# A change to a kernel

A Trainium2 kernel in raw Bass. Each change is traced through the code before it is run; then its result is given, and at the end why.

## The inputs

From the reference program:

~~~python
kernel_name = 'mk_decoder_preln_d1_seqx_r4_1f12a7'
~~~

The reference program's inputs, by name, type and shape:

~~~text
x: float32 [4, 1024, 256]
ctx_1024: float32 [4, 77, 256]
itok_BxS_1_4095: int32 [4, 1024]
L0_attn_in_proj_w: float32 [1024, 256]
L0_attn_conv_w: float32 [512, 1, 4]
L0_attn_x_proj_w: float32 [96, 512]
L0_attn_dt_proj_w: float32 [512, 64]
L0_attn_dt_proj_b: float32 [512]
L0_attn_A_log: float32 [512, 16]
L0_attn_D: float32 [512]
L0_attn_out_proj_w: float32 [256, 512]
L0_xattn_Wq: float32 [256, 256]
L0_xattn_bq: float32 [256]
L0_xattn_Wk: float32 [256, 256]
L0_xattn_bk: float32 [256]
L0_xattn_Wv: float32 [256, 256]
L0_xattn_bv: float32 [256]
L0_xattn_Wo: float32 [256, 256]
L0_xattn_bo: float32 [256]
L0_ffn_gate_w: float32 [8, 256]
L0_ffn_gate_up_w: float32 [8, 2048, 256]
L0_ffn_down_w: float32 [8, 256, 1024]
~~~

## The kernel

This version passes the check below. Parts that the changes do not touch are left out, as marked.

~~~python
import numpy as np
import concourse.bass as bass
from concourse import mybir
from collections import namedtuple
from contextlib import ExitStack
F32, BF16, I32, U32 = mybir.dt.float32, mybir.dt.bfloat16, mybir.dt.int32, mybir.dt.uint32
ACT = mybir.ActivationFunctionType
ALU = mybir.AluOpType
AXX = mybir.AxisListType.X
P = 128
BANK = 512
EPS = 1e-5
# ... lines 13 to 16 left out
STEPS = PAIRS + SINGLES
# ... lines 18 to 21 left out
NSLOTS = 8 * 4096 + 2 * P * 40
# ... lines 23 to 73 left out
def offsets():
    found, at = {}, 0
    for name, width in STATE_MAP:
        found[name] = at
        at += width
    for under, names in [*ATTENTION_MAP.items(), *EXPERTS_MAP.items()]:
        at_name = found[under]
        for name, width in names:
            found[name] = at_name
# ... lines 83 to 95 stand in the diff
    N = a_log.shape[1]
    R = dtproj_w.shape[0]
    KD = DM // P
    KE = ED // P
    CT = BANK
    TI = CT // P
    HALVES = T // CT
    NCH = NB * HALVES
    STEPS = N * KE
    TOTAL = NCH * STEPS
    ONE_ROW, C0, B0 = R, R + 32, R + 32 + N
    A_RING, BXT, HC = 6, 3, 4
# ... lines 108 to 115 left out
    with ExitStack() as ctx:
        def sem(name):
            return ctx.enter_context(nc.semaphore(name))
# ... lines 119 to 133 left out
        xnT = place("m_xnT", [P, KD, CT])
# ... lines 135 to 151 left out
        ps = ctx.enter_context(nc.psum_tensor("m_ps", [P, 8, BANK], F32))
        parts = attention(sem, ident, ps)
        Y, BX, J = 0, 4, 6
# ... lines 155 to 159 left out
        xt_done, in_done, z_done = sem("m_xt_done"), sem("m_in_done"), sem("m_z_done")
        yt_done, xp_done, bt_done = sem("m_yt_done"), sem("m_xp_done"), sem("m_bt_done")
        dt_done, ut_done, out_done = sem("m_dt_done"), sem("m_ut_done"), sem("m_out_done")
        emptied = [sem("m_emptied0"), sem("m_emptied1")]
# ... lines 164 to 170 left out
        scan_done, hc_done, y_done, carried = sem("m_scan_done"), sem("m_hc_done"), sem("m_y_done"), sem("m_carried")
        d_done, gated = sem("m_d_done"), sem("m_gated")
        N_CONST = 16 * 9
        LN = 2 * TI + 2
        bank_of = {"XT": (0, 1), "IN": (0, 1, 0, 1), "YT": (0, 0, 0, 0), "Z": (1, 0, 1, 0), "XP": (1,),
# ... lines 176 to 213 left out
        nth, fills = {}, [0, 0]
        for h in range(0, NCH + 1):
            for kind, i in order:
                c = h - 1 if kind in ("YT", "OUT") else h if kind == "KV" else h + 1
                if 0 <= c < NCH and (kind != "KV" or h == NCH - 1):
                    nth[kind, c, i] = fills[bank_of[kind][i]]
                    fills[bank_of[kind][i]] += 1
        first_bank = {"XT": (J, J + 1), "IN": (Y, Y + 1, Y + 2, Y + 3), "Z": (J, J + 1, Y + 2, Y + 3), "XP": (Y,),
                      "BT": (Y + 1,), "DT": (J, J + 1, BX, BX + 1), "UT": (Y, J, J + 1, Y + 1)}
        first_emptied = {kind: sem(f"m_first_{kind.lower()}") for kind in first_bank}
        def bank(kind, c, i=0):
            return ps[:, J + bank_of[kind][i] if c or kind not in first_bank else first_bank[kind][i], :]
        def wait_emptied(eng, kind, c, i=0):
            if c == 0 and kind in first_bank:
                eng.wait_ge(first_emptied[kind], i + 1)
            else:
                eng.wait_ge(emptied[bank_of[kind][i]], nth[kind, c, i] + 1)
        def empties(ins, kind, c, i=0):
            ins.then_inc(first_emptied[kind] if c == 0 and kind in first_bank else emptied[bank_of[kind][i]], 1)
        def rows_of_pool(row):
            return row // N * len(POOL_STATES) + sum(n < row % N for n in POOL_STATES)
        def wait_bxT(eng, row):
            eng.wait_ge(bxT_ready, TI * (row - rows_of_pool(row)))
            if rows_of_pool(row):
                eng.wait_ge(bxT_made, TI * rows_of_pool(row))
        def slots(body, attend):
            for h in range(-2, NCH + 1):
                for s in range(STEPS):
# ... lines 242 to 248 stand in the diff
        def _(sp):
            sp.dma_start(x_in[:], xv[0]).then_inc(x_loaded, 16)
            sp.dma_start(ident[:], ident_c).then_inc(w_in_loaded, 16)
# ... lines 252 to 263 left out
            def load_c(h, g):
# ... lines 265 to 267 left out
                sp.dma_start(c_bc[:, g * G:(g + 1) * G, :],
                             src.unsqueeze(0).to_broadcast([P, G, CT])).then_inc(cb_loaded[g], 16)
            for h in range(-1, NCH + 1):
                has_p, has_e = h + 1 < NCH, h - 1 >= 0
                if h + 2 < NCH:
                    sp.wait_ge(xt_done, KD * (h + 2))
                    sp.dma_start(x_in[:], xv[h + 2]).then_inc(x_loaded, 16)
                if h == NCH - 1:
                    sp.wait_ge(z_done, TI * NCH)
                    sp.wait_ge(ut_done, KE * NCH)
                    sp.wait_ge(dt_done, KE * NCH)
                    sp.wait_ge(a_ready, STEPS * (NCH - 1))
                    wait_bxT(sp, N * (NCH - 1))
                    sp.wait_ge(x1_stored, 16 * 2)
                    parts.load_constants(sp)
# ... lines 283 to 286 left out
                if h == NCH:
                    sp.wait_ge(hc_done, TOTAL // 2)
                    sp.wait_ge(d_done, KE * NCH)
# ... lines 290 to 295 stand in the diff
                    sp.wait_ge(c_stored, 16 * (h + 2))
                    for g in range(NG - 1):
                        load_c(h, g)
# ... lines 299 to 304 left out
            sp.wait_ge(x1_stored, 16 * NCH)
            parts.keep_chunks(sp)
        @block.gpsimd
        def _(pool):
# ... lines 309 to 314 left out
            def tail_sums(c):
# ... lines 316 to 321 left out
                for k in range(1, TAIL):
# ... lines 323 to 327 left out
                    p.tensor_tensor(tail_sum[:, :, 0:some], tail_sum[:, :, 0:some], tail_tmp[:, :, 0:some],
                                    ALU.add).then_inc(tail_step, 1)
            def scale_u(k):
# ... lines 331 to 341 left out
                p.tensor_tensor(bxT[:, row % BXT, i, :], uT[c % 2][:, i, :],
                                bT[:, c % 2, i, n:n + 1].to_broadcast([P, ED]), ALU.mult).then_inc(bxT_made, 1)
            def pair(k):
# ... lines 345 to 348 left out
                pool.wait_ge(scan_done, s + 2)
# ... lines 350 to 353 left out
                p.tensor_tensor(hc_ring[:, k % HC, :, :], h_ring[:, n % 2, e:e + 2, :],
                                c_bc[:, n, :].unsqueeze(1).to_broadcast([P, 2, CT]), ALU.mult).then_inc(hc_done, 1)
            def normalise(c):
                pool.wait_ge(rstd_ready, c + 1)
                for i in range(TI):
                    p.tensor_scalar(x_in[:, i, :], x_in[:, i, :], nmean[:, i:i + 1], rstd[:, i:i + 1],
                                    ALU.add, ALU.mult).then_inc(xn_ready, 1)
# ... lines 361 to 371 left out
            def slot(h, s, at, has_p, has_s, has_e):
# ... lines 373 to 534 left out
        def _(dve):
# ... lines 536 to 553 left out
            def conv(c, e, k):
# ... lines 555 to 567 left out
                ins = v.scalar_tensor_tensor(out=xc[:, e, k:CT], in0=src[:, 0:CT - k], scalar=wconv[:, e, tap:tap + 1],
# ... lines 569 to 580 left out
            def spread(c):
# ... lines 582 to 584 left out
                v.tensor_scalar(rstd[:], mv[:, :, 1], EPS, None, ALU.add).then_inc(ln_step, 1)
# ... lines 586 to 615 left out
            def slot(h, s, at, has_p, has_s, has_e):
# ... lines 617 to 629 left out
                if has_e and s in GATE_AT:
                    dve.wait_ge(y_done, STEPS * h)
                    dve.wait_ge(z_silu, h)
                    for i in (0, 1) if s == GATE_AT[0] else (2, 3):
                        z = zT[(h - 1) % 2][:, i, :]
                        v.tensor_tensor(z, ps[:, Y + i, :], z, ALU.mult).then_inc(gated, 1)
                if has_p:
# ... lines 637 to 640 left out
                    for i in range(TI):
                        if s == Z_OUT_AT[i]:
                            if i == 0 and c >= 2:
                                dve.wait_ge(yt_done, KE * (c - 1))
# ... lines 645 to 650 left out
                if h == NCH - 1 and s in ANGLE_AT:
                    parts.angle(dve, ANGLE_AT.index(s))
                if h == NCH - 1:
                    for i in range(2, 4):
                        if s == KV_OUT_AT[i]:
                            wait_emptied(dve, "KV", h, i - 2)
                            empties(parts.fill_out_dve(dve, i, bank("KV", h, i)), "KV", h, i)
                if has_e:
                    for i in range(2):
                        if s == OUT_OUT_AT[i]:
                            dve.wait_ge(out_done, 2 * (h - 1) + i + 1)
                            dve.wait_ge(res_loaded, 16 * h)
# ... lines 663 to 669 stand in the diff
            def begin(kind, c, i=0):
                if (kind, c, i) in nth and nth[kind, c, i]:
                    pe.wait_ge(emptied[bank_of[kind][i]], nth[kind, c, i])
                return bank(kind, c, i)
            def turned(out, src, done):
                for i in range(TI):
                    last = t.transpose(out[:, i * P:(i + 1) * P], src(i), ident[:])
                last.then_inc(done, 1)
            def bx(k):
# ... lines 679 to 681 left out
                if k >= 2:
                    pe.wait_ge(scan_done, k - 1)
                turned(ps[:, BX + k % 2, :], lambda i: bxT[:, row % BXT, i, e * P:(e + 1) * P], bx_done)
            def y(k):
                c, n, e = k // STEPS, k % STEPS // KE, k % KE
                pe.wait_ge(hc_done, k // 2 + 1)
                for i in range(TI):
                    if n == 0 and e == 0 and c > 0:
                        pe.wait_ge(gated, TI * (c - 1) + i + 1)
                    last = t.matmul(ps[:, Y + i, e * P:(e + 1) * P], hc_ring[:, k // 2 % HC, e % 2, i * P:(i + 1) * P],
                                    ident[:], is_transpose=True, start=(n == 0 and e == 0), stop=(n == N - 1),
                                    skip_group_check=True)
                last.then_inc(y_done, 1)
            def d_term(c, e):
                if c == 0 and e == 0:
                    pe.wait_ge(diag_ready, KE)
                for i in range(TI):
                    last = t.matmul(ps[:, Y + i, e * P:(e + 1) * P], xc[:, e, i * P:(i + 1) * P], diag[:, e, :],
                                    start=False, stop=False, skip_group_check=True)
                last.then_inc(d_done, 1)
# ... lines 702 to 704 left out
            def project_x(c, e, k):
                if e == 0 and k == 0:
                    wait_emptied(pe, "XT", c, 0)
                    wait_emptied(pe, "XT", c, 1)
                out = begin("IN", c, e) if k == 0 else bank("IN", c, e)
                last = t.matmul(out, w_in[:, k, e * P:(e + 1) * P], xnT[:, k, :], start=(k == 0), stop=(k == KD - 1))
                if k == KD - 1:
                    last.then_inc(in_done, 1)
            def project_z(c, i, k):
                out = begin("Z", c, i) if k == 0 else bank("Z", c, i)
                last = t.matmul(out, xnT[:, k, i * P:(i + 1) * P], w_in[:, k, ED:2 * ED], start=(k == 0),
                                stop=(k == KD - 1))
                if k == KD - 1:
                    last.then_inc(z_done, 1)
            def project_xc(c, k):
# ... lines 720 to 725 left out
                last = t.matmul(bank("XP", c), w_x[:, k, :], xc[:, k, :], start=(k == 0), stop=(k == KE - 1))
                if k == KE - 1:
                    last.then_inc(xp_done, 1)
# ... lines 729 to 760 left out
            def slot(h, s, at, has_p, has_s, has_e):
# ... lines 762 to 814 left out
                if has_e:
                    for i in range(TI):
                        for k in range(KE):
                            if s == OUT_AT[i // 2] + 2 * (i % 2) + k // 2:
# ... lines 819 to 822 left out
                                last = t.matmul(bank("OUT", h - 1, i // 2)[:, i % 2 * DM:(i % 2 + 1) * DM],
                                                ygT[:, k, i * P:(i + 1) * P], w_out[:, k, :], start=(k == 0),
                                                stop=(k == KE - 1))
                                if i % 2 == 1 and k == KE - 1:
                                    last.then_inc(out_done, 1)
            pe.wait_ge(w_in_loaded, 32)
            turn = parts.pe_program(pe)
            def attend(g):
                if g == ATTEND_AT[0, 2][0]:
# ... lines 832 to 838 stand in the diff
            slots(slot, attend)
def attention_parts(nc, place, weights, sem, ident, ps, experts, x1, ctx_t, pos, wq, wk, wv, wo, bq, bk, bv, bo, head_mask_c, v_mask_c,
                    inv_freq_c, gate_w, rank_c, route_c, rec_c, blank_c, steps_c, x2, xn2, spare, slots, tables):
    NBR, T, DM = x1.shape
    M = ctx_t.shape[1] // NBR
    NH, HD, E = 16, 16, gate_w.shape[1]
    HP = NH // 2
    KD = DM // P
    CH = BANK
    TI = CH // P
    NC = NBR * T // CH
    CB = T // CH
    HM = HP // 2 * M
    SCALE = HD ** -0.5
    UNITS = v_mask_c.shape[1]
    ROWS = [min(P, HP * M - g * P) for g in range(UNITS)]
    TWO_PI = 2 * np.pi
# ... lines 856 to 858 left out
    ROUND = 1.5 * 2 ** 23
    PI_IN = 3.1415925
    CAP = NBR * T
    NT = NC * TI
    HT = 2 * TI
    TOTAL = HT * NC
    HALVES = 2 * NC
    FIRST = -2 * HT
    P_RING, T_RING = 3, 3
    START = -HT
# ... lines 869 to 871 left out
    X_RING = 5
    xa = [place(f"t_xa{n}", [P, TI, DM]) for n in range(X_RING)]
    wq_sb, wk_sb, wv_sb, wo_sb = (place(f"t_{n}", [P, KD, DM]) for n in ("wq", "wk", "wv", "wo"))
    bq_bc, bv_bc, bo_bc = (place(f"t_{n}", [P, DM]) for n in ("bq", "bv", "bo"))
    gw_sb, bk_col = place("t_gw", [P, KD, E]), place("t_bk", [P, KD])
    mask, inv_freq = place("t_mask", [P, HP]), place("t_inv_freq", [P, HD // 2])
    v_rows = place("t_v_rows", [P, NBR, DM])
    kT, ctx = place("t_kT", [P, KD, NBR * M]), place("t_ctx", [P, KD, NBR * M])
    k_blk, v_all = place("t_k_blk", [P, KD, NBR, HP * M]), place("t_v_all", [P, NBR, UNITS, DM])
    v_mask = place("t_v_mask", [P, UNITS, HP])
    pos_i, pos_f = place("t_pos_i", [P, NC * TI], I32), place("t_pos_f", [P, NC * TI])
    ang, turns, sin_t, cos_t, tmp_t = (place(f"t_trig{i}", [P, NC * TI, HD // 2]) for i in range(5))
# ... lines 884 to 887 left out
    xn, xnT = place("t_xn", [P, TI, DM]), place("t_xnT", [P, KD, CH])
    q_in, q_rot = place("t_q", [P, TI, DM]), place("t_q_rot", [P, TI, DM])
    rope_a, rope_b = place("t_rope_a", [P, TI, NH, HD // 2]), place("t_rope_b", [P, TI, NH, HD // 2])
# ... lines 891 to 907 left out
    eid, first = place("t_eid", [1, STEPS]), place("t_first", [1, STEPS])
    S_BANK, J_BANK, O_BANK, T_BANK = 0, 4, 5, 6
    angle_consts, k_consts, consts = sem("t_angle_consts"), sem("t_k_consts"), sem("t_consts")
    k_done, k_blocks = sem("t_k_done"), sem("t_k_blocks")
    v_done, v_masked = sem("t_v_done"), sem("t_v_masked")
    v_spread = [sem("t_v_spread0"), sem("t_v_spread1")]
    trig_step, sin_done = sem("t_trig_step"), sem("t_sin_done")
    x_loaded = sem("t_x_loaded")
    ln1, log1, rstd1_ready, xn_ready = sem("t_ln1"), sem("t_log1"), sem("t_rstd1_ready"), sem("t_xn_ready")
    ln2, log2, rstd2_ready, xn2_ready = sem("t_ln2"), sem("t_log2"), sem("t_rstd2_ready"), sem("t_xn2_ready")
# ... lines 918 to 924 stand in the diff
    tr_done, tr_evac, pv_done, o_evac = sem("t_tr_done"), sem("t_tr_evac"), sem("t_pv_done"), sem("t_o_evac")
    lg_kept, chosen, gap_ready, gap_exp = sem("t_lg_kept"), sem("t_chosen"), sem("t_gap_ready"), sem("t_gap_exp")
    rk_done, rstep, placed, scattered = sem("t_rk_done"), sem("t_rstep"), sem("t_placed"), [sem("t_scattered0"), sem("t_scattered1")]
# ... lines 928 to 931 left out
    for u in range(UNITS):
        filled = 0
        while filled < ROWS[u]:
            row = (u * P + filled) % M
            runs.append((u, filled, row, min(M - row, ROWS[u] - filled)))
            filled += runs[-1][-1]
    N_ANGLE, N_K, N_CONST = 16 * 2, 16 * (3 + KD), 16 * 12
    LN, ROPE = 2 * TI + 1, 6
    jobs_at = [[("XT", 0, 1), ("XT", 1, 1)], [("Q", 0, 1)], [("Q", 1, 1), ("NT", 0, -2)],
                [("NT", 1, -2), ("RK", 0, -3)], [("LG", 0, -2)], [], [("OUT", 0, -1), ("QT", 0, 1)],
                [("OUT", 1, -1), ("QT", 1, 1)]]
# ... lines 943 to 953 stand in the diff
        return c if (g - offset) % HT == 0 and 0 <= c < NC else None
    def units(g):
        half, at = g // TI, g % TI
        found = [(half - 2, 4)] if at == 0 else [(half - 1, 0), (half - 1, 1)] if at == 1 else [(half - 1, at)]
        return [(h, u) for h, u in found if 0 <= h < HALVES]
    def products(g):
        half, at = g // TI, g % TI
        found = [(half - 2, 3)] if at == 0 else [(half - 2, 4)] if at == 1 else \
            [(half - 1, 0), (half - 1, 1)] if at == 2 else [(half - 1, 2)]
        return [(h, u) for h, u in found if 0 <= h < HALVES]
# ... lines 964 to 967 left out
    def probs_of(g):
        return probs[:, g // TI % P_RING, g % TI, :].rearrange("p (h m) -> p h m", m=M)
    def scores_of(g):
        two = ps[:, S_BANK + 2 * (g % 2):S_BANK + 2 * (g % 2) + 2, 0:HM]
        return two.rearrange("p a (h m) -> p a h m", m=M)
    job_bank = ps[:, J_BANK, :]
# ... lines 974 to 976 left out
    def late_bank(kind, c, i=0):
        return ps[:, (J_BANK, T_BANK + 1)[LATE[kind, c, i][0]], :]
    def wait_late(eng, kind, c, i=0):
        b, n = LATE[kind, c, i]
        eng.wait_ge(late[b], n + 1)
    def late_emptied(ins, kind, c, i=0):
        ins.then_inc(late[LATE[kind, c, i][0]], 1)
# ... lines 984 to 987 left out
    def load_x(sp, c):
        if c:
            sp.wait_ge(x_loaded, 16 * c)
        sp.dma_start(xa[c % X_RING][:], x1c[c]).then_inc(x_loaded, 16)
    def load_constants(sp):
# ... lines 993 to 1007 left out
        sp.dma_start(slots.rearrange("(p j) d -> p (j d)", p=P), blank_c).then_inc(blanked, 16)
        load_x(sp, 1)
    def spread_values(sp):
# ... lines 1011 to 1013 left out
    def fills(i):
        return KD if i < KD else 2 * KD
    def fill(pe, i, j, bank):
        t = nc.tensor
        n = j % KD
        if i < KD:
            pe.wait_ge(k_consts, N_K)
            ins = t.matmul(bank[:, 0:NBR * M], wk_sb[:, n, i * P:(i + 1) * P], ctx[:, n, :], start=(n == 0), stop=(n == KD - 1))
            if j == fills(i) - 1:
                ins.then_inc(k_done, 1)
        else:
            pe.wait_ge(consts, N_CONST)
            half = j // KD
            b = 2 * (i - KD) + half
            ins = t.matmul(bank[0:M, half * DM:(half + 1) * DM], ctx[:, n, b * M:(b + 1) * M], wv_sb[:, n, :],
                           start=(n == 0), stop=(n == KD - 1))
            if j == fills(i) - 1:
                ins.then_inc(v_done, 1)
    def angle(dve, n):
# ... lines 1033 to 1038 left out
        if n == 0:
            ins = v.tensor_copy(pos_f[:], pos_i[:])
        if n == 1:
            ins = v.tensor_tensor(ang[:], pos_f[:].unsqueeze(2).to_broadcast(wide),
                                  inv_freq[:].unsqueeze(1).to_broadcast(wide), ALU.mult)
        if n == 2:
            ins = v.tensor_scalar(turns[:], ang[:], 1 / TWO_PI, ROUND, ALU.mult, ALU.add)
        if n == 3:
            ins = v.tensor_scalar(turns[:], turns[:], ROUND, None, ALU.subtract)
        if n in (4, 5, 6):
            ins = v.scalar_tensor_tensor(out=ang[:], in0=turns[:], scalar=-(C1, C2, C3)[n - 4], in1=ang[:],
                                         op0=ALU.mult, op1=ALU.add)
        if n == 7:
            ins = v.tensor_scalar(ang[:], ang[:], PI_IN, -PI_IN, ALU.min, ALU.max)
        if n == 8:
            ins = v.scalar_tensor_tensor(out=tmp_t[:], in0=ang[:], scalar=-1.0, in1=ang[:], op0=ALU.mult, op1=ALU.min)
        if n == 9:
            ins = v.tensor_scalar(tmp_t[:], tmp_t[:], np.pi / 2, None, ALU.add)
        ins.then_inc(trig_step, 1)
    def fill_out_act(act, c, bank):
        act.wait_ge(k_consts, N_K)
        act.wait_ge(k_done, c + 1)
        return nc.scalar.activation(kT[:, c, :], bank[:, 0:NBR * M], ACT.Identity, bias=bk_col[:, c:c + 1])
    def fill_out_dve(dve, i, bank):
        j = i - KD
        dve.wait_ge(consts, N_CONST)
        dve.wait_ge(v_done, j + 1)
# ... lines 1066 to 1074 stand in the diff
        def keep_x2(c):
            if c < NC - 1:
                wait_emptied(sp, "OUT", c, 1)
# ... lines 1078 to 1082 left out
            sp.dma_start(x2c[c], xa[c % X_RING][:]).then_inc(x2_stored, 16)
# ... lines 1084 to 1088 left out
        for c in range(NC - 2):
            keep_x2(c)
            keep_xn2(c)
            if c + X_RING < NC:
                sp.wait_ge(x2_stored, 16 * (c + 1))
                load_x(sp, c + X_RING)
        sp.wait_ge(tabled, 3)
        sp.wait_ge(qt_done, KD * NC)
# ... lines 1097 to 1104 left out
        sp.wait_ge(s_done, TOTAL)
# ... lines 1106 to 1112 left out
        sp.wait_ge(out_done, 2 * NC)
# ... lines 1114 to 1120 left out
        sp.wait_ge(x2_stored, 16 * NC)
        sp.wait_ge(xn2_kept, 16 * NC)
        sp.wait_ge(nt_done, KD * NC)
        weights.load_w1(sp, 3)
# ... lines 1125 to 1130 stand in the diff
            pool.wait_ge(v_spread[1 if b else 0], 16 * len(runs))
            n = ROWS[u]
            v = v_all[0:n, b, u, :].rearrange("p (a h d) -> p a h d", a=2, d=HD)
            tt(v, v, v_mask[0:n, u, :].unsqueeze(1).unsqueeze(3).to_broadcast([n, 2, HP, HD]),
               ALU.mult).then_inc(v_masked, 1)
        def mask_values(b):
            for u in range(UNITS):
                mask_value(b, u)
        def normalise(g):
# ... lines 1140 to 1150 stand in the diff
                wait_emptied(pool, "Q", c, 0)
            if k:
# ... lines 1153 to 1165 stand in the diff
                pool.wait_ge(placed, c + 1)
                if c == 0:
                    pool.wait_ge(blanked, 16 * 3)
            nc.gpsimd.indirect_dma_start(
                out=slots, out_offset=bass.IndirectOffsetOnAxis(ap=pos_u[:, c % 2, k, i:i + 1], axis=0),
                in_=rec[:, c * TI + i, k, :], in_offset=None).then_inc(scattered[c % 2], 16)
        steps_of = ex.pool(pool)
        def drain():
            normalise(TOTAL - 1)
            for n in range(TOTAL - SCATTER_AT - C5 * HT + HT, 2 * TI):
# ... lines 1176 to 1183 left out
            pool.wait_ge(placed, NC)
# ... lines 1185 to 1187 left out
            pool.wait_ge(x2_stored, 16 * NC)
            steps_of.rest(1)
        def slot(g):
            if g == TOTAL:
                return drain()
            c, q = g // HT, g % HT
            if g == START:
                nc.gpsimd.memset(zero_rows[:], 0.0).then_inc(zeroed, 1)
                pool.wait_ge(consts, N_CONST)
            if g == -2:
# ... lines 1198 to 1204 stand in the diff
            if 0 <= c < NC and q == 1:
                pool.wait_ge(xn_ready, TI * c + TI)
                tt(xa[c % X_RING][:], xa[c % X_RING][:], bo_bc[:].unsqueeze(1).to_broadcast([P, TI, DM]),
                   ALU.add).then_inc(bo_added, 1)
# ... lines 1209 to 1216 left out
            if g == TOTAL - 2:
# ... lines 1218 to 1220 left out
        return slot
    def act_program(act):
# ... lines 1223 to 1233 left out
        def exps(g):
            act.wait_ge(max_done, g + 1)
            half = g // TI
            if half >= P_RING and g % TI == 0:
                act.wait_ge(tr_done, UNITS * (half - P_RING) + UNITS)
            src, dst = scores_of(g), probs_of(g)
            for h in range(HP):
                last = a.activation(dst[:, h, :], src[:, h // (HP // 2), h % (HP // 2), :], ACT.Exp,
                                    bias=nmax[:, g % 2, h:h + 1])
            last.then_inc(exp_done, 1)
        def turned(h, u):
            k, n = UNITS * h + u, ROWS[u]
            act.wait_ge(tr_done, k + 1)
            if k >= T_RING:
                act.wait_ge(pv_done, k - T_RING + 1)
            a.activation(pT[0:n, k % T_RING, :], ps[0:n, T_BANK + k % 2, :], ACT.Copy).then_inc(tr_evac, 1)
        def head_out(h):
# ... lines 1251 to 1253 left out
            a.activation(oT[:, h // 2 % 2, h % 2, :], ps[:, O_BANK, :], ACT.Copy).then_inc(o_evac, 1)
        def angle_tables():
            act.wait_ge(trig_step, 8)
            a.activation(sin_t[:], ang[:], ACT.Sin).then_inc(sin_done, 1)
            act.wait_ge(trig_step, 10)
            a.activation(cos_t[:], tmp_t[:], ACT.Sin).then_inc(sin_done, 1)
# ... lines 1260 to 1274 left out
        def drain():
# ... lines 1276 to 1286 left out
            turned(L, 4)
# ... lines 1288 to 1305 left out
                steps_of.gate_up(1, g)
            steps_of.rest(2)
        def slot(g):
# ... lines 1309 to 1315 stand in the diff
            if 0 <= g < TOTAL:
                exps(g)
            for h, u in units(g):
                turned(h, u)
            for kind, k, i in jobs(g):
                if kind == "XT":
# ... lines 1322 to 1328 stand in the diff
                        act.wait_ge(s_done, HT * (k - 2) + HT)
                    a.activation(qT[:, k % 2, i, :], job_bank, ACT.Copy, scale=SCALE).then_inc(emptied, 1)
                if kind == "NT":
# ... lines 1332 to 1334 left out
                    a.activation(xn2T[:, i, :], job_bank, ACT.Copy).then_inc(emptied, 1)
# ... lines 1336 to 1338 left out
            if q == 0 and 0 <= c - 2 < NC:
                root(rstd2, ln2, log2, c - 2, rstd2_ready)
            if q == 1 and 0 <= c - 2 < NC:
                normed(c - 2)
            if q == 6 and 0 <= c + 2 < NC:
                root(rstd1, ln1, log1, c + 2, rstd1_ready)
# ... lines 1345 to 1356 stand in the diff
            for i in range(TI):
                dve.wait_ge(chain, LN * c + i + 1)
                v.bn_aggr(mv[:, i, :], st[:, i, :]).then_inc(chain, 1)
            dve.wait_ge(chain, LN * c + 2 * TI)
            v.tensor_scalar(rstd[:], mv[:, :, 1], EPS, None, ALU.add).then_inc(chain, 1)
        def apply(c, out, mv, rstd, rstd_ready, ready):
            dve.wait_ge(rstd_ready, c + 1)
            for i in range(TI):
                v.tensor_scalar(out[:, i, :], xa[c % X_RING][:, i, :], mv[:, i, 0:1], rstd[:, i:i + 1],
                                ALU.subtract, ALU.mult).then_inc(ready, 1)
# ... lines 1367 to 1384 left out
        def then(ins):
            done[0] += 1
            ins.then_inc(rstep, 1)
            dve.wait_ge(rstep, done[0])
        index, index_past, index_cap = (route[:, k * E:(k + 1) * E] for k in range(3))
# ... lines 1390 to 1396 left out
        def choose(c, part):
# ... lines 1398 to 1414 left out
            if part == 3:
                then(v.tensor_tensor(both[:], one[:, 0, :, :], one[:, 1, :, :], ALU.add))
                v.tensor_tensor_scan(upto[:].rearrange("p e i -> p (e i)"), segment,
                                     both[:].rearrange("p e i -> p (e i)"), 0.0, ALU.mult, ALU.add).then_inc(chosen, 1)
                v.tensor_tensor(gap[:, c % 2, :], best[:, 1, :], best[:, 0, :], ALU.subtract).then_inc(gap_ready, 1)
# ... lines 1420 to 1428 left out
        def place(c):
# ... lines 1430 to 1435 left out
            if c <= C5:
                v.sem_inc(emptied, 1)
# ... lines 1438 to 1454 left out
        def table(lo, hi):
            v.tensor_copy(tables[:, 0, lo:hi], eid[:, lo:hi]).then_inc(tabled, 1)
            v.tensor_copy(tables[:, 1, lo:hi], first[:, lo:hi]).then_inc(tabled, 1)
            v.tensor_scalar(tables[:, 2, lo:hi], eid[:, lo:hi], 16.0, 16.0, ALU.mult, ALU.add).then_inc(tabled, 1)
# ... lines 1459 to 1522 left out
        def projected(c, i):
            dve.wait_ge(out_done, 2 * c + i + 1)
            dve.wait_ge(bo_added, c + 1)
            x = xa[c % X_RING][:, 2 * i:2 * i + 2, :]
            late_emptied(v.tensor_tensor(x, late_bank("OUT", c, i).rearrange("p (i d) -> p i d", d=DM), x, ALU.add),
                         "OUT", c, i)
# ... lines 1529 to 1568 left out
        def slot(g):
            if g == TOTAL:
                return drain()
            c, q = g // HT, g % HT
            if g == START:
                dve.wait_ge(consts, N_CONST)
            if 0 <= g - 1 < TOTAL - 2:
                recip(g - 1)
            if 0 <= g + 1 < TOTAL:
                maxima(g + 1)
            if g >= TOTAL - 2:
                recip(g)
            for kind, k, i in jobs(g):
                if kind == "Q":
# ... lines 1583 to 1590 stand in the diff
                    x = xa[k % X_RING][:, 2 * i:2 * i + 2, :]
                    v.tensor_tensor(x, job_bank.rearrange("p (i d) -> p i d", d=DM), x, ALU.add).then_inc(emptied, 1)
                if kind == "LG":
# ... lines 1594 to 1601 stand in the diff
                if q == 3:
                    dve.wait_ge(x_loaded, 16 * (c + 3))
                if q in (3, 4):
# ... lines 1605 to 1608 left out
                if q == 7:
                    if c + 2:
                        dve.wait_ge(xt_done, KD * (c + 2))
                    apply(c + 2, xn, mv1, rstd1, rstd1_ready, xn_ready)
            if q == 7 and 0 <= c - 1 < NC:
# ... lines 1614 to 1622 left out
            if q == 0 and 0 <= c - 2 < NC:
                shift(c - 2, nmr2, mv2, rstd2, rstd2_ready, nmr2_ready)
        return slot
    def pe_program(pe):
        t = nc.tensor
        def turned(src, done, bank=job_bank):
            for i in range(TI):
                last = t.transpose(bank[:, i * P:(i + 1) * P], src(i), ident[:])
            last.then_inc(done, 1)
        def projected(i, src, w, done, bank=job_bank):
            for n in range(2):
                tile = 2 * i + n
                for m in range(KD):
                    last = t.matmul(bank[:, n * DM:(n + 1) * DM], src(m)[:, tile * P:(tile + 1) * P],
                                    w[:, m, :], start=(m == 0), stop=(m == KD - 1))
            last.then_inc(done, 1)
        def logits(bank):
            for j in range(TI):
                for m in range(KD):
                    last = t.matmul(bank[:, j * E:(j + 1) * E], xn2T[:, m, j * P:(j + 1) * P], gw_sb[:, m, :],
                                    start=(m == 0), stop=(m == KD - 1))
            last.then_inc(lg_done, 1)
        def ranks(c):
            pe.wait_ge(chosen, c + 1)
            bank, flat = rank_bank(c), upto[:].rearrange("p e i -> p (e i)")
            t.matmul(bank[:, 0:E * TI], rank_w[:, 1, :], flat, start=True, stop=False)
            t.matmul(bank[:, 0:E * TI], rank_w[:, 0, :], both[:].rearrange("p e i -> p (e i)"),
                     start=False, stop=True)
# ... lines 1651 to 1665 stand in the diff
                pe.wait_ge(o_evac, 2 * c + 2)
                projected(i, lambda m: oT[:, c % 2, m, :], wo_sb, out_done)
            if kind == "NT":
                pe.wait_ge(xn2_ready, TI * c + TI)
                turned(lambda j: xn2s[:, c % 2, j, i * P:(i + 1) * P], nt_done)
            if kind == "LG":
                wait_emptied(pe, "NT", c, 1)
                logits(job_bank)
            if kind == "RK":
                ranks(c)
        def scores(g):
# ... lines 1677 to 1681 left out
            for n in range(2):
                last = t.matmul(ps[:, S_BANK + 2 * (g % 2) + n, 0:HM], qT[:, c % 2, hf, i * P:(i + 1) * P],
                                k_blk[:, hf, c // CB, n * HM:(n + 1) * HM], start=True, stop=True)
            last.then_inc(s_done, 1)
        def turn(h, u):
            k, n = UNITS * h + u, ROWS[u]
            if u == 0:
                pe.wait_ge(norm_done, TI * h + TI)
            if k >= 2:
                pe.wait_ge(tr_evac, k - 1)
            for i in range(TI):
                last = t.transpose(ps[0:n, T_BANK + k % 2, i * P:(i + 1) * P],
                                   probs[:, h % P_RING, i, u * P:u * P + n], ident[:])
            last.then_inc(tr_done, 1)
# ... lines 1696 to 1706 left out
        def late_job(kind, c, i=0):
# ... lines 1708 to 1727 left out
        def drain():
# ... lines 1729 to 1738 left out
            pe.wait_ge(emptied, nth["RK", C5, 0])
# ... lines 1740 to 1764 left out
            for g in range(1, 4):
                steps_of.gate_up(1, g)
            steps_of.rest(2)
# ... lines 1768 to 1775 stand in the diff
                turn(h, u)
            todo = jobs(g)
            ahead = 1 if g < TOTAL else 0
            for kind, c, i in todo[:ahead]:
                job(kind, c, i)
            for h, u in products(g):
                times_v(h, u)
# ... lines 1783 to 1789 stand in the diff
    E, D, F2 = gate_up_w.shape
    KD, KF = D // P, F2 // 2 // P
    NSLOT = slots.shape[0]
# ... lines 1793 to 1807 left out
    def load_meta(sp, s):
        row = sp.value_load(tables[0:1, 1, s:s + 1], min_val=0, max_val=NSLOT - 2 * P)
        n, lo = len(tiles_of(s)), tiles_of(s)[0]
# ... lines 1811 to 1813 left out
def experts_parts(nc, place, sem, ident, weights, xn2, tables, out, ps, gu_at, y_at, x_at, tabled, exp_done, o_evac, late_j,
# ... lines 1815 to 1817 left out
    _, E, KF, D = w2.shape
    F = KF * P
    KD = D // P
    X_RING = 4
# ... lines 1822 to 1833 left out
    x_loaded = [sem(f"e_x_loaded{i}") for i in range(X_RING)]
# ... lines 1835 to 1859 left out
    def pool_program(pool):
        def gather(s):
            if s >= X_RING:
                pool.wait_ge(x_turned, s - X_RING + 1)
            pool.wait_ge(meta_loaded[s % M_RING], 16 * (s // M_RING + 1))
            lo, n = tiles_of(s)[0], len(tiles_of(s))
            nc.gpsimd.tensor_copy(who[:, lo:lo + n], meta[:, lo:lo + n, 0]).then_inc(who_ready, 1)
# ... lines 1867 to 1885 left out
    def act_program(act):
# ... lines 1887 to 1905 left out
    def dve_program(dve):
        def gate_up(s, g):
            k = first_group[s] + g
            dve.wait_ge(g_ready, k + 1)
            if s >= 2 and g == 0:
                dve.wait_ge(y_done, s - 1)
            n = chunks_of[s]
            nc.vector.tensor_tensor(h_out(s, g), gact[:, k % 2, :].rearrange("p (f t) -> p f t", f=n),
                                    gu_bank(s, g, 1).rearrange("p (f t) -> p f t", f=n),
                                    ALU.mult).then_inc(h_ready, 1)
        def down(s):
            dve.wait_ge(y_done, s + 1)
            if s >= 2:
                dve.wait_ge(added, 16 * (tiles_of(s - 2)[-1] + 1))
            for i, tile in enumerate(tiles_of(s)):
                last = nc.vector.tensor_scalar(y[:, s % 2, i, :], y_bank(s)[:, i * D:(i + 1) * D],
                                               meta[:, tile, 1:2], None, ALU.mult)
            last.then_inc(y_ready, 1)
        def rest(begin):
            for s in range(begin, STEPS):
                gate_up(s, 0)
                down(s - 1)
                for g in range(1, groups_of[s]):
                    gate_up(s, g)
            down(STEPS - 1)
        return Steps(None, gate_up, down, rest)
    def pe_program(pe):
        t = nc.tensor
        def turn_x(s):
# ... lines 1935 to 1942 left out
            for c in range(KD):
                for i in range(n):
                    last = t.transpose(x_bank(s)[:, (c * n + i) * P:(c * n + i + 1) * P],
# ... lines 1946 to 1994 left out
def decoder_layer(nc, a, out):
    NB, T, DM = a["x"].shape
# ... lines 1997 to 2001 left out
    x1 = nc.dram_tensor("x1", (NB, T, DM), F32).ap()
    xn2 = nc.dram_tensor("xn2", (NTOK + P, DM), F32).ap()
    slots = nc.dram_tensor("slots", (NSLOTS, 2), F32).ap()
    x2 = out[0:NTOK, :].rearrange("(b t) d -> b t d", b=NB)
    with ExitStack() as ctx:
        tables = ctx.enter_context(nc.sbuf_tensor("tables", [1, 3, STEPS], I32))
        start = -(-nc.sbuf_base // 32) * 32
        ctx.enter_context(nc.sbuf_tensor("arena", [P, ARENA], F32))
        def place(name, shape, dt=F32):
            return nc.alloc_sbuf_tensor_at(name, shape, dt, offset=start + 4 * MAP[name])
        def sem(name):
            return ctx.enter_context(nc.semaphore(name))
# ... lines 2014 to 2024 left out
def kernel(**inputs):
# ... lines 2026 to 2028 left out
    B, T, D = i["x"].shape
    ED, _, KC = i["L0_attn_conv_w"].shape
    N = i["L0_attn_A_log"].shape[1]
    E = i["L0_ffn_gate_w"].shape[0]
    HD = 16
# ... lines 2034 to 2038 left out
    M = i["ctx_1024"].shape[1]
# ... lines 2040 to 2069 left out
~~~

## The check

Each version is built for the chip and then run in the instruction-level simulator with its race detector on. The run must end, and the outputs must be finite and agree with the reference within bounds. A version can fail by a data race, a semaphore race, a deadlock, NaN or inf, wrong values, a read of memory that it has not written, or a refusal by the build. The simulator fills memory that was never written with NaN and refuses most reads of bytes that still belong to an earlier tile.

## Change 1, to the kernel above

~~~diff
--- before.py
+++ after.py
@@ -83,13 +83,14 @@
             at_name += width
     return found, at
 MAP, ARENA = offsets()
-ATTEND_AT = {(-1, 50): range(-16, -10), (-1, 60): (-10,), (0, 0): (-9,), (0, 2): (-8,), (0, 21): (-7,), (0, 22): (-6,),
-             (0, 23): (-5,), (0, 24): (-4,), (0, 51): (-3,), (0, 53): (-2,), (0, 55): (-1,)}
+ATTEND_AT = {(-1, 50): range(-16, -10), (-1, 60): (-10,), (0, 0): (-9,), (0, 2): (-8,), (0, 20): (-7, -6), (0, 23): (-5,),
+             (0, 24): (-4,), (0, 51): (-3, -2), (0, 52): (-1,), (0, 54): (0,), (0, 56): (1,)}
+FIRST_LEFT = 1 + max(g for found in ATTEND_AT.values() for g in found)
 Weights = namedtuple("Weights", "w1 w2 meta w1_loaded w2_loaded meta_loaded load_w1 load_w2 load_meta")
 Experts = namedtuple("Experts", "sp pool act dve pe")
 Steps = namedtuple("Steps", "turn_x gate_up down rest")
 PoolSteps = namedtuple("PoolSteps", "gather scatter rest")
-Parts = namedtuple("Parts", "load_constants spread_values fills fill angle fill_out_act fill_out_dve keep_chunks pool_program act_program dve_program pe_program first last")
+Parts = namedtuple("Parts", "load_constants spread_values load_more fills fill angle fill_out_act fill_out_dve keep_chunks pool_program act_program dve_program pe_program first last")
 def mamba_phase(nc, place, ident, x, in_w, conv_w, xproj_w, dtproj_w, dtproj_b, a_log, d_vec, out_w, ident_c, c_rows_dram, x1, attention):
     NB, T, DM = x.shape
     ED, KC = conv_w.shape
@@ -242,7 +243,7 @@
                     body(h, s, STEPS * h + s, 0 < h + 1 < NCH, 0 <= h < NCH, h - 1 >= 0)
                     for g in ATTEND_AT.get((h - NCH, s), ()):
                         attend(g)
-            for g in range(0, parts.last):
+            for g in range(FIRST_LEFT, parts.last):
                 attend(g)
         block = ctx.enter_context(nc.Block())
         @block.sync
@@ -290,6 +291,8 @@
                     wait_emptied(sp, "KV", NCH - 1, 2)
                     wait_emptied(sp, "KV", NCH - 1, 3)
                     parts.spread_values(sp)
+                    sp.wait_ge(yt_done, KE * NCH)
+                    parts.load_more(sp)
                 if has_p:
                     wait_emptied(sp, "XP", h + 1)
                     sp.dma_start(c_rows(h), xd_rows[C0:C0 + N, :]).then_inc(c_stored, 16)
@@ -663,7 +666,12 @@
                             r = x_res[:, 2 * i:2 * i + 2, :]
                             empties(v.tensor_tensor(r, bank("OUT", h - 1, i).rearrange("p (i d) -> p i d", d=DM), r,
                                                     ALU.add), "OUT", h - 1, i)
-            slots(slot, parts.dve_program(dve))
+            turn = parts.dve_program(dve)
+            def attend(g):
+                if g == ATTEND_AT[0, 2][0]:
+                    dve.wait_ge(scan_done, TOTAL)
+                turn(g)
+            slots(slot, attend)
         @block.tensor
         def _(pe):
             t = nc.tensor
@@ -832,7 +840,7 @@
                     pe.wait_ge(scan_done, TOTAL)
                 if g == -1:
                     pe.wait_ge(gated, TI * NCH)
-                if g == 0:
+                if g == FIRST_LEFT:
                     for n in range(2):
                         pe.wait_ge(emptied[n], fills[n])
                 turn(g)
@@ -918,7 +926,8 @@
     nmr2_ready = sem("t_nmr2_ready")
     xt_done, q_done, qt_done = sem("t_xt_done"), sem("t_q_done"), sem("t_qt_done")
     out_done, nt_done, lg_done = sem("t_out_done"), sem("t_nt_done"), sem("t_lg_done")
-    emptied = sem("t_emptied")
+    emptied, o_emptied = sem("t_emptied"), sem("t_o_emptied")
+    rope_first = sem("t_rope_first")
     rope_step, bo_added = sem("t_rope_step"), sem("t_bo_added")
     s_done, max_done, exp_done = sem("t_s_done"), sem("t_max_done"), sem("t_exp_done")
     sum_done, recip_done, norm_done = sem("t_sum_done"), sem("t_recip_done"), sem("t_norm_done")
@@ -943,11 +952,19 @@
     CHOOSE_AT, SHARE_AT, PLACE_AT, GAP_AT, SCATTER_AT = (22, 22, 24, 24), 26, 27, 25, 28
     def jobs(g):
         return [(kind, g // HT + ahead, i) for kind, i, ahead in jobs_at[g % HT] if 0 <= g // HT + ahead < NC]
-    nth = {job: n for n, job in enumerate(job for g in range(FIRST, TOTAL) for job in jobs(g))}
+    IN_O = (("XT", 0, 1), ("Q", 0, 1))
+    nth = {job: n for n, job in enumerate(job for g in range(FIRST, TOTAL) for job in jobs(g) if job not in IN_O)}
     C5, C6, C7 = NC - 3, NC - 2, NC - 1
     nth["RK", C5, 0] = len(nth)
     def wait_emptied(eng, kind, c, i=0):
-        eng.wait_ge(emptied, nth[kind, c, i] + 1)
+        if (kind, c, i) in IN_O:
+            eng.wait_ge(o_emptied, IN_O.index((kind, c, i)) + 1)
+        else:
+            eng.wait_ge(emptied, nth[kind, c, i] + 1)
+    def empties(ins, kind, c, i=0):
+        ins.then_inc(o_emptied if (kind, c, i) in IN_O else emptied, 1)
+    def bank_of(kind, c, i=0):
+        return ps[:, O_BANK if (kind, c, i) in IN_O else J_BANK, :]
     ROPE_AT = (3, 3, 4, 4, 5, 5)
     def chunk_at(g, offset):
         c = (g - offset) // HT
@@ -1066,9 +1083,11 @@
         return nc.vector.tensor_tensor(v_rows[0:M, 2 * j:2 * j + 2, :],
                                        bank[0:M, :].rearrange("p (i d) -> p i d", d=DM),
                                        bv_bc[0:M, :].unsqueeze(1).to_broadcast([M, 2, DM]), ALU.add)
+    def load_more(sp):
+        for c in range(2, X_RING - 1):
+            load_x(sp, c)
     def keep_chunks(sp):
-        for c in range(2, X_RING):
-            load_x(sp, c)
+        load_x(sp, X_RING - 1)
         sp.wait_ge(zeroed, 1)
         for rows in spare:
             sp.dma_start(rows, zero_rows[:]).then_inc(blanked, 16)
@@ -1125,6 +1144,16 @@
         for s in range(M_AHEAD, EARLY):
             weights.load_meta(sp, s)
         ex.sp(sp)
+    def turn_by(eng, c, k, lo, hi):
+        def half(t, n):
+            return t[:, lo:hi, :].rearrange("p i (h d) -> p i h d", d=HD)[:, :, :, n * HD // 2:(n + 1) * HD // 2]
+        def table(t):
+            return t[:, c * TI + lo:c * TI + hi, :].unsqueeze(2).to_broadcast([P, hi - lo, NH, HD // 2])
+        ra, rb = rope_a[:, lo:hi, :, :], rope_b[:, lo:hi, :, :]
+        out, in0, in1, op = ((ra, half(q_in, 0), table(cos_t), ALU.mult), (rb, half(q_in, 1), table(sin_t), ALU.mult),
+                             (half(q_rot, 0), ra, rb, ALU.subtract), (ra, half(q_in, 1), table(cos_t), ALU.mult),
+                             (rb, half(q_in, 0), table(sin_t), ALU.mult), (half(q_rot, 1), ra, rb, ALU.add))[k]
+        return eng.tensor_tensor(out, in0, in1, op)
     def pool_program(pool):
         tt = nc.gpsimd.tensor_tensor
         def mask_value(b, u):
@@ -1140,11 +1169,7 @@
             pool.wait_ge(recip_done, g + 1)
             tt(probs_of(g), probs_of(g), rtotal[:, g % 2, :].unsqueeze(2).to_broadcast([P, HP, M]),
                ALU.mult).then_inc(norm_done, 1)
-        def half(t, n):
-            return t[:].rearrange("p i (h d) -> p i h d", d=HD)[:, :, :, n * HD // 2:(n + 1) * HD // 2]
-        def rope(c, k):
-            def table(t):
-                return t[:, c * TI:(c + 1) * TI, :].unsqueeze(2).to_broadcast([P, TI, NH, HD // 2])
+        def rope(c, k, lo=0, hi=TI):
             if k == 0:
                 pool.wait_ge(sin_done, 2)
                 wait_emptied(pool, "Q", c, 1)
@@ -1153,13 +1178,7 @@
                 pool.wait_ge(rope_step, ROPE * c + k)
             if k == 2 and c:
                 pool.wait_ge(qt_done, KD * c)
-            ins = (lambda: tt(rope_a[:], half(q_in, 0), table(cos_t), ALU.mult),
-                   lambda: tt(rope_b[:], half(q_in, 1), table(sin_t), ALU.mult),
-                   lambda: tt(half(q_rot, 0), rope_a[:], rope_b[:], ALU.subtract),
-                   lambda: tt(rope_a[:], half(q_in, 1), table(cos_t), ALU.mult),
-                   lambda: tt(rope_b[:], half(q_in, 0), table(sin_t), ALU.mult),
-                   lambda: tt(half(q_rot, 1), rope_a[:], rope_b[:], ALU.add))[k]()
-            ins.then_inc(rope_step, 1)
+            turn_by(nc.gpsimd, c, k, lo, hi).then_inc(rope_step, 1)
         def scatter(c, n):
             k, i = n // TI, n % TI
             if n == 0 and c <= C5:
@@ -1198,7 +1217,10 @@
                 mask_values(0)
             if 0 <= g - 1 < TOTAL:
                 normalise(g - 1)
-            if 0 <= c + 1 < NC:
+            if g == START + 2:
+                for k in range(ROPE):
+                    rope(0, k, 2, TI)
+            if 0 < c + 1 < NC:
                 for k in range(ROPE):
                     if q == ROPE_AT[k]:
                         rope(c + 1, k)
@@ -1309,7 +1331,7 @@
             if g == TOTAL:
                 return drain()
             c, q = g // HT, g % HT
-            if g == START + 1:
+            if g == START - 1:
                 angle_tables()
             if g % TI == 2 and 0 <= g // TI - 2 < HALVES:
                 head_out(g // TI - 2)
@@ -1322,7 +1344,7 @@
                     act.wait_ge(xt_done, KD * k + i + 1)
                     if i == 0 and k:
                         act.wait_ge(q_done, 2 * k)
-                    a.activation(xnT[:, i, :], job_bank, ACT.Copy).then_inc(emptied, 1)
+                    empties(a.activation(xnT[:, i, :], bank_of(kind, k, i), ACT.Copy), kind, k, i)
                 if kind == "QT":
                     act.wait_ge(qt_done, KD * k + i + 1)
                     if k >= 2:
@@ -1345,12 +1367,11 @@
         return slot
     def dve_program(dve):
         v = nc.vector
-        def key_blocks():
+        def key_blocks(c):
             dve.wait_ge(k_consts, N_K)
-            for c in range(KD):
-                for h in range(HP):
-                    v.tensor_scalar(k_blk[:, c, :, h * M:(h + 1) * M], kT[:, c, :].rearrange("p (b m) -> p b m", m=M),
-                                    mask[:, h:h + 1], None, ALU.mult).then_inc(k_blocks, 1)
+            for h in range(HP):
+                v.tensor_scalar(k_blk[:, c, :, h * M:(h + 1) * M], kT[:, c, :].rearrange("p (b m) -> p b m", m=M),
+                                mask[:, h:h + 1], None, ALU.mult).then_inc(k_blocks, 1)
         def measure(c, i, st, chain):
             v.bn_stats(st[:, i, :], xa[c % X_RING][:, i, :]).then_inc(chain, 1)
         def spread(c, st, mv, rstd, chain):
@@ -1583,8 +1604,15 @@
                     dve.wait_ge(q_done, 2 * k + i + 1)
                     if k:
                         dve.wait_ge(rope_step, ROPE * k)
-                    v.tensor_tensor(q_in[:, 2 * i:2 * i + 2, :], job_bank.rearrange("p (i d) -> p i d", d=DM),
-                                    bq_bc[:].unsqueeze(1).to_broadcast([P, 2, DM]), ALU.add).then_inc(emptied, 1)
+                    empties(v.tensor_tensor(q_in[:, 2 * i:2 * i + 2, :], bank_of(kind, k, i).rearrange("p (i d) -> p i d", d=DM),
+                                            bq_bc[:].unsqueeze(1).to_broadcast([P, 2, DM]), ALU.add), kind, k, i)
+                    if k == 0 and i == 1:
+                        dve.wait_ge(sin_done, 2)
+                        wait_emptied(dve, "Q", 0, 0)
+                        for n in range(ROPE):
+                            if n:
+                                dve.wait_ge(rope_first, n)
+                            turn_by(v, 0, n, 0, 2).then_inc(rope_first, 1)
                 if kind == "OUT":
                     dve.wait_ge(out_done, 2 * k + i + 1)
                     dve.wait_ge(bo_added, k + 1)
@@ -1594,8 +1622,10 @@
                     dve.wait_ge(lg_done, k + 1)
                     v.tensor_copy(lg[:].rearrange("p e i -> p i e"),
                                   job_bank[:, 0:TI * E].rearrange("p (i e) -> p i e", e=E)).then_inc(emptied, 1)
+            if g == START:
+                key_blocks(0)
             if g == START + 3:
-                key_blocks()
+                key_blocks(1)
             if g in LIST_AT:
                 list_early(LIST_AT.index(g))
             if 0 <= c + 2 < NC:
@@ -1651,15 +1681,18 @@
             t.matmul(bank[:, E * TI:E * TI + E], rank_w[:, 1, :], upto[:, :, TI - 1],
                      start=True, stop=True).then_inc(rk_done, 1)
         def job(kind, c, i):
-            if nth[kind, c, i]:
+            if nth.get((kind, c, i)):
                 pe.wait_ge(emptied, nth[kind, c, i])
             if kind == "XT":
                 pe.wait_ge(xn_ready, TI * c + TI)
-                turned(lambda j: xn[:, j, i * P:(i + 1) * P], xt_done)
+                turned(lambda j: xn[:, j, i * P:(i + 1) * P], xt_done, bank_of(kind, c, i))
             if kind == "Q":
+                wait_emptied(pe, "XT", c, 0)
                 wait_emptied(pe, "XT", c, 1)
-                projected(i, lambda m: xnT[:, m, :], wq_sb, q_done)
+                projected(i, lambda m: xnT[:, m, :], wq_sb, q_done, bank_of(kind, c, i))
             if kind == "QT":
+                if c == 0:
+                    pe.wait_ge(rope_first, ROPE)
                 pe.wait_ge(rope_step, ROPE * c + ROPE)
                 turned(lambda j: q_rot[:, j, i * P:(i + 1) * P], qt_done)
             if kind == "OUT":
@@ -1768,8 +1801,8 @@
         def slot(g):
             if g == TOTAL:
                 return drain()
-            if g == -1:
-                pe.wait_ge(k_blocks, KD * HP)
+            if g in (-1, TI - 1):
+                pe.wait_ge(k_blocks, HP * (g // TI + 2))
             if 0 <= g + 1 < TOTAL:
                 scores(g + 1)
             for h, u in units(g):
@@ -1783,7 +1816,7 @@
             for kind, c, i in todo[ahead:]:
                 job(kind, c, i)
         return slot
-    return Parts(load_constants, spread_values, fills, fill, angle, fill_out_act, fill_out_dve, keep_chunks, pool_program, act_program, dve_program, pe_program, FIRST, TOTAL + 1)
+    return Parts(load_constants, spread_values, load_more, fills, fill, angle, fill_out_act, fill_out_dve, keep_chunks, pool_program, act_program, dve_program, pe_program, FIRST, TOTAL + 1)
 def tiles_of(s):
     return (2 * s, 2 * s + 1) if s < PAIRS else (PAIRS + s,)
 def expert_weights(place, sem, tables, slots, gate_up_w, down_w):
~~~

### Trace

1. Hunks in order.
- ATTEND_AT: steps -7 and -6 share (0,20); -3 and -2 share (0,51); -1 is at 52, 0 at 54, 1 at 56; FIRST_LEFT = 2.
- `slots` starts its leftover loop at 2.
- SP: `yt_done` wait, then `load_more`, at h == NCH.
- DVE: `scan_done` wait at g = -8.
- PE: the drain of mamba's `emptied` moves from g = 0 to g = 2.
- Semaphores: new `o_emptied` and `rope_first`.
- IN_O jobs use bank 5 (`O_BANK`) and leave `nth`.
- xa[2] and xa[3] load earlier; `keep_chunks` loads xa[4].
- `turn_by`: the rope of chunk 0 is split between DVE (tiles 0:2) and Pool (2:4).
- ACT: `angle_tables` moves from g = -7 to g = -9.
- `key_blocks` is split by c; the PE `k_blocks` wait is split; `job` changes.

2. Job numbering. TI = 4 and HT = 8, so START = -8. `jobs` returns (kind, chunk, i), so IN_O names XT chunk 0 half 1 and Q chunk 0 half 1. The new `nth` gives XT(0,0)=0, Q(0,0)=1, QT(0,0)=2. Do the increments agree? XT(0,0) raises `emptied` to 1 on ACT and Q(0,0) raises it to 2 on DVE. The two IN_O evacuations go through `empties` to `o_emptied`, 1 then 2. `nth["RK", C5, 0] = len(nth)` shrinks by the same two. The counts agree.

3. Job(XT,0,1) has `nth.get` None, hence no wait. Who held bank 5? Mamba's BX is banks 4 and 5, last read by scans; PE waits `scan_done, TOTAL` at g = -8 before that job. Q(0,1) overwrites bank 5 after `wait_emptied(pe, "XT", c, 1)`, that is `o_emptied` >= 1. Q(0,0) now needs both xnT halves, and the added `wait_emptied(pe, "XT", c, 0)` supplies the one that serial numbering used to imply.

4. The next user of bank 5 is `times_v`, first at g = 6. DVE's read of Q(0,1) raises `o_emptied` to 2. Pool's rope waits for that and raises `rope_step` to 6, for which PE waits at QT(0,0). This orders the read before the reuse.

5. Rope of chunk 0. DVE tiles 0:2 read q_in[:, 0:2], written by Q(0,0); `wait_emptied(dve, "Q", 0, 0)` is `emptied` >= 2. The Trainium skill says a same-engine read-after-write on VectorE is not safe without a semaphore, and here `rope_first` >= n stands before each later step. Step 2 reads ra and rb after 2 increments; step 3 rewrites ra after 3. Pool writes rope_a[:, 2:4], rope_b[:, 2:4] and q_rot[:, 2:4]: disjoint. Every operand is SBUF and the ops are the mult, subtract and add that Pool's rope already ran on these tensors, so GpSimd is legal here, and shapes are [P,2,16,8] on all sides.

6. Does rope of chunk 1 on Pool (0:4) overrun DVE's slices? It waits for Q(1,1) emptied. That follows PE's Q(1) matmuls, issued after PE passed `rope_first` >= 6 at QT(0,0). DVE's rewrite of q_in for chunk 1 waits for `q_done`, behind the same point, and for `rope_step` 6. Later q_rot writes wait for `qt_done`. All ordered.

7. Deadlock at (0,20). DVE and Pool at -6 wait for `sin_done` 2. ACT issues it at g = -9, at (0,0), after `trig_step` 8 and 10, which DVE reaches in h = NCH-1. PE at -7 and -6 needs ACT's XT evacuations from g = -8. No engine waits on a later slot of another.

8. `key_blocks(0)` at g = -8 reads kT[:,0]. DVE waited for KV evacuations 0 and 1 in h = NCH-1 through `wait_emptied(dve, "KV", h, i - 2)`. The writes reach k_blk 21 slots earlier. PE at g = -1 waits 8·(-1+2) = 8 and at g = 3 waits 8·2 = 16. That matches if hf is 0 for steps 0..3 and 1 for 4..7; `scores`' index line is left out.

9. What lies under k_blk is in the hidden map. The added `dve.wait_ge(scan_done, TOTAL)` covers scan inputs, and PE's transposes feeding the scans. Could that wait block DVE on scans it has not issued? The scan's slot lag is left out. PE already waited for the same count at the same slot, but that does not prove DVE's issue order; this stays open.

10. SP `load_more`: `yt_done, KE * NCH` comes from chunk NCH-1's YT in h = NCH. YT needs `gated` and its bank evacuations, not SP's later work; `res_loaded` is needed only at OUT, after YT. Then `load_x(2)` waits x_loaded 32 and `load_x(3)` waits 48, so increments stay serial. The source x1 chunks 2 and 3 need their stores done; the printed wait is only 16*2, in h = NCH-1. Lines 283-286 and 299-304 hold the `has_e` work on SP, probably the residual reload behind earlier stores. Not decidable from the print.

11. Consumer side: DVE measures chunk 2 at g = 3 after x_loaded 48, in the leftover loop. xa[4] follows `x1_stored, 16 * NCH`.

12. Steps 0 and 1 before mamba's end. PE at 0: `scores(1)` in banks 2,3 and XT of chunk 1 in bank 4. At 1: `scores(2)` in banks 0,1 and Q in bank 4. Y banks 0..3 are free through `gated` at g = -1. Do they touch banks 6 and 7, where OUT still accumulates? `units(0)` gives half -2 and `units(1)` gives half -1, both empty; `products` is empty too. First T_BANK use is at g = 4, after the drain wait at g = 2.

13. `gated` at (0,52): must DVE's gate be issued at a slot up to 52? DVE at g = -1 runs `maxima(0)`, which needs PE's scores. y of the next chunk waits for the gate of the last from its first row, so GATE_AT is early in a slot group; the constant itself is hidden.

14. ACT's `exps(0)` at (0,54) writes probs while OUT may still run. It waits `max_done`, behind `scores(0)`, behind PE's work up to slot 52. Whether probs shares bytes with ygT, w_out or x_res is hidden, as is sin_t and cos_t against mamba's last chunk. ang, turns and tmp_t of the same family were already written in h = NCH-1.

15. Weighing. Every printed chain closes: bank 5, both counters, the split rope, the k_blocks thresholds and the bank drain. The riskiest new accesses are the earlier writes into shared arena bytes (k_blk at -8, xa[2] and xa[3], probs at 0). Their lines are `dve.wait_ge(scan_done, TOTAL)`, `sp.wait_ge(yt_done, KE * NCH)` and the scores chain. No printed line shows a fault, so the forecast is a pass; if it fails, a data race over an overlay is the likeliest.

Verdict before the run: it passes the check (chance of passing: 66 in 100).

### Result

The version passed the check.

## Why change 1 passed

A near version failed with a data race:

~~~text
RaceCondition: Single-core race (core 0)
READ(t_q_130) without proper synchronization with prior op WRITE(t_q_130) which is DVE instruction #906, but this READ is only synchronized with DVE instructions through #893.
Prior Instruction I-10936 : DVE TensorTensor wait:S[t_q_done]>=1 out=[dt.float32@t_q_130_set:[[1024, 128], [1, 512]]] in=[dt.float32@m_ps_set+2048:[[4096, 128], [1, 512]], dt.float32@t_bq_101_set:[[256, 128], [0, 2], [1, 256]]] op=AluOpType.add  update:S[t_emptied]++1
[cut]
~~~

From that version to this one:

~~~diff
--- before.py
+++ after.py
@@ -91,5 +91,5 @@
 Steps = namedtuple("Steps", "turn_x gate_up down rest")
 PoolSteps = namedtuple("PoolSteps", "gather scatter rest")
-Parts = namedtuple("Parts", "load_constants spread_values fills fill angle fill_out_act fill_out_dve keep_chunks pool_program act_program dve_program pe_program first last")
+Parts = namedtuple("Parts", "load_constants spread_values load_more fills fill angle fill_out_act fill_out_dve keep_chunks pool_program act_program dve_program pe_program first last")
 def mamba_phase(nc, place, ident, x, in_w, conv_w, xproj_w, dtproj_w, dtproj_b, a_log, d_vec, out_w, ident_c, c_rows_dram, x1, attention):
     NB, T, DM = x.shape
@@ -292,4 +292,6 @@
                     wait_emptied(sp, "KV", NCH - 1, 3)
                     parts.spread_values(sp)
+                    sp.wait_ge(yt_done, KE * NCH)
+                    parts.load_more(sp)
                 if has_p:
                     wait_emptied(sp, "XP", h + 1)
@@ -1082,7 +1084,9 @@
                                        bank[0:M, :].rearrange("p (i d) -> p i d", d=DM),
                                        bv_bc[0:M, :].unsqueeze(1).to_broadcast([M, 2, DM]), ALU.add)
+    def load_more(sp):
+        for c in range(2, X_RING - 1):
+            load_x(sp, c)
     def keep_chunks(sp):
-        for c in range(2, X_RING):
-            load_x(sp, c)
+        load_x(sp, X_RING - 1)
         sp.wait_ge(zeroed, 1)
         for rows in spare:
@@ -1605,4 +1609,5 @@
                     if k == 0 and i == 1:
                         dve.wait_ge(sin_done, 2)
+                        wait_emptied(dve, "Q", 0, 0)
                         for n in range(ROPE):
                             if n:
@@ -1812,5 +1817,5 @@
                 job(kind, c, i)
         return slot
-    return Parts(load_constants, spread_values, fills, fill, angle, fill_out_act, fill_out_dve, keep_chunks, pool_program, act_program, dve_program, pe_program, FIRST, TOTAL + 1)
+    return Parts(load_constants, spread_values, load_more, fills, fill, angle, fill_out_act, fill_out_dve, keep_chunks, pool_program, act_program, dve_program, pe_program, FIRST, TOTAL + 1)
 def tiles_of(s):
     return (2 * s, 2 * s + 1) if s < PAIRS else (PAIRS + s,)
~~~

The easiest break was the first DVE rope of chunk 0. `turn_by(v, 0, n, 0, 2)` reads q_in tiles 0 and 1, which Q(0,0) wrote earlier on the same engine. At n = 0 there is no `rope_first` wait, and `sin_done` says nothing about q_in.

The line that keeps it right is `wait_emptied(dve, "Q", 0, 0)`. Q(0,0) has nth 1, so DVE waits for `emptied` >= 2. XT(0,0) gives 1 and Q(0,0) gives 2. The next increment, QT(0,0)'s, comes only after `rope_first` reaches 6.

The near version lacks that line. Its message names the unordered write: `t_q_130`, 512 elements, read from `m_ps` at offset 2048 (bank 4), waiting `t_q_done` >= 1 and raising `t_emptied`. That is Q(0,0). The READ's instruction is cut; it is likely DVE's first rope product, since Pool's chunk-0 rope reads only tiles 2 and 3. In the kernel before the change, Pool ran the whole rope behind `wait_emptied(pool, "Q", c, 0)`.

The deciding rule, in the message and on the VectorE page, is that program order on DVE does not make a read after a write safe. The page also reports that one intervening DVE op removed the stale read it measured, and Q(0,1) stands between here; harm on a chip is not run.

The trace in hindsight. Step 5 decided it: it quotes the wait and counts it as `emptied` >= 2.

Step 3 is false in "supplies the one that serial numbering used to imply": Q(0,0) still has nth 1, so `job` itself waits `emptied` >= 1, and the added XT wait repeats it.

Step 12 is false in "First T_BANK use is at g = 4": `units(4)` gives half -1, empty; the first is `units(5)` with half 0, still after the drain at g = 2.

The pass settles, for the simulator, the open doubts of steps 9, 10 and 14 (scan wait, x1 stores, arena overlays). Steps 8, 9, 10, 13 and 14 rested partly on left-out lines; 13 guessed GATE_AT.

To carry over. When work moves from another engine onto VectorE, the engine that wrote its input, check that the wait on that earlier write moves with it, for the first step of the chain too.
